# A change to a kernel

A Trainium2 kernel in raw Bass. Each change is traced through the code before it is run; then its result is given, and at the end why.

## The inputs

From the reference program:

~~~python
kernel_name = 'mk_adaln_d2_jaxref_r8_0a7223'
~~~

The reference program's inputs, by name, type and shape:

~~~text
L0_attn_x: float32 [4, 512, 256]
L0_attn_Wq: float32 [256, 256]
L0_attn_Wkv: float32 [32, 256]
L0_attn_Wo: float32 [256, 256]
L0_ffn_router_weight: float32 [64, 256]
L0_ffn_router_bias: float32 [64]
L0_ffn_expert_bias: float32 [64, 256]
L0_c: float32 [4, 256]
L0_wmod: float32 [256, 1536]
L1_attn_Wq: float32 [2048, 256]
L1_attn_Wk: float32 [2048, 256]
L1_attn_Wv: float32 [2048, 256]
L1_attn_Wo: float32 [256, 2048]
L1_attn_gq: float32 [128]
L1_attn_gk: float32 [128]
L1_ffn_lut: float32 [16]
L1_ffn_gate_idx: int32 [688, 256]
L1_ffn_up_idx: int32 [688, 256]
L1_ffn_down_idx: int32 [256, 688]
L1_c: float32 [4, 256]
L1_wmod: float32 [256, 1536]
~~~

## The kernel

This version passes the check below. Parts that the changes do not touch are left out, as marked.

~~~python
from contextlib import ExitStack
import concourse.bass as bass
from concourse import mybir
F32 = mybir.dt.float32
F32R = mybir.dt.float32r
BF16 = mybir.dt.bfloat16
I32 = mybir.dt.int32
ALU = mybir.AluOpType
ACT = mybir.ActivationFunctionType
AX = mybir.AxisListType
P = 128
NB = 4
SEQ = 512
QT = SEQ // P
D = 256
KT = D // P
NH = 16
HD0 = 16
HD1 = 128
HG = 4
NG = NH // HG
ITEMS = HG * QT
NE = 64
TOPK = 8
INTER = 688
MT = -(-INTER // P)
LAST = INTER - (MT - 1) * P
LUT = 16
NMOD = 6
SA, CA, GA, SB, CB, GB = range(NMOD)
EPS = 1e-5
NEWTON = 3
NEG = -1e30
Q_SLOT = (0, 0, 0, 1, 1, 2, 2, 1)
K_SLOT = (0, 1, 2, 0, 1, 0, 1, 2)
SLOTS = len(Q_SLOT)
LAG = 2
LAG1 = 3
SCORE_BANKS = (3, 4, 2)
ORDER = (0, 3, 1, 2)
class Chain:
    def __init__(self, eng, sem):
        self.eng, self.sem, self.base, self.n = eng, sem, 0, 0
    def begin(self, base):
        self.base, self.n = base, 0
    def step(self, ins):
        self.n += 1
        ins.then_inc(self.sem, 1)
        self.eng.wait_ge(self.sem, self.base + self.n)
def rsqrt(dve, ch, y, t, v):
    ch.step(dve.tensor_scalar(t.bitcast(I32), v.bitcast(I32), 1, None, ALU.arith_shift_right))
    ch.step(dve.tensor_scalar(y.bitcast(I32), t.bitcast(I32), -1.0, float(0x5F3759DF), ALU.mult, ALU.add))
    for _ in range(NEWTON):
        ch.step(dve.tensor_tensor(t, y, y, ALU.mult))
        ch.step(dve.scalar_tensor_tensor(out=t, in0=t, scalar=-0.5, in1=v, op0=ALU.mult, op1=ALU.mult))
        ch.step(dve.scalar_tensor_tensor(out=y, in0=t, scalar=1.5, in1=y, op0=ALU.add, op1=ALU.mult))
def f32(ap):
    return ap.bitcast(F32)
def build(nc, a, out):
    x_v = a["x"].rearrange("b (t p) d -> p (b t) d", p=P)
    out_v = out.rearrange("b (t p) d -> p (b t) d", p=P)
    q_parts = nc.dram_tensor("q_parts", (3, D, NB * SEQ), BF16).ap()
    h1_saved = nc.dram_tensor("h1_saved", (NB, P, 2 * KT * SEQ), F32).ap()
    wffn_saved = nc.dram_tensor("wffn_saved", (P, 2 * KT * INTER + MT * D), F32).ap()
    with ExitStack() as top:
        sems = {}
        def sem(name):
            if name not in sems:
                sems[name] = top.enter_context(nc.semaphore(name))
            return sems[name]
        def sb(stack, name, shape, dt=F32):
            return stack.enter_context(nc.sbuf_tensor(name, shape, dt))
        bank = [top.enter_context(nc.psum_tensor(f"bank{i}", [P, 512], F32)) for i in range(8)]
        x = sb(top, "x", [P, NB * QT, D])
        mod1 = sb(top, "mod1", [P, NB, NMOD, D])
        identf = sb(top, "identf", [P, P])
        identb = sb(top, "identb", [P, P], BF16)
        maskb = sb(top, "maskb", [P, P], BF16)
        pad = sb(top, "pad", [P, 32])
        hN = sb(top, "hN", [P, QT, D])
        hH = sb(top, "hH", [P, KT, SEQ], F32R)
        hL = sb(top, "hL", [P, KT, SEQ], F32R)
        stats = sb(top, "stats", [P, QT, 6])
        mv = sb(top, "mv", [P, QT, 2])
        sm = sb(top, "sm", [P, 4, 2 * ITEMS])
        negmax = sb(top, "negmax", [P, ITEMS])
        sums = sb(top, "sums", [P, ITEMS])
        rsum = sb(top, "rsum", [P, ITEMS])
        probs = sb(top, "probs", [P, 4, SEQ])
        ytmp = sb(top, "ytmp", [P, 2, D])
# ... lines 91 to 99 left out
        w0H = sb(s0, "w0H", [P, KT, W0N], F32R)
        w0L = sb(s0, "w0L", [P, KT, W0N], F32R)
        WQ, WK, WV, WO, WR = (slice(o, o + n) for o, n in
                              ((0, D), (D, P), (D + P, HD0), (D + P + HD0, D), (2 * D + P + HD0, NE)))
        ebias = sb(s0, "ebias", [NE, D])
        rbias = sb(s0, "rbias", [P, NE])
# ... lines 106 to 110 left out
        kst = sb(s0, "kst", [P, NB * SEQ], BF16)
        v0 = sb(s0, "v0", [P, NB * QT, HD0])
        qst = sb(s0, "qst", [P, NH * SEQ], BF16)
        pT0 = sb(s0, "pT0", [P, 2, SEQ])
        oTok = sb(s0, "oTok", [P, QT, D])
        oH0 = sb(s0, "oH0", [P, KT, SEQ], F32R)
        oL0 = sb(s0, "oL0", [P, KT, SEQ], F32R)
        lg = sb(s0, "lg", [P, QT, NE])
        ex = sb(s0, "ex", [P, QT, NE])
        rest = sb(s0, "rest", [P, QT, NE])
        top8 = sb(s0, "top8", [P, QT, TOPK])
        rsm = sb(s0, "rsm", [P, 4, QT])
        wT = sb(s0, "wT", [NE, SEQ])
# ... lines 124 to 157 left out
        def xb(b, t, n=1):
            return x[:, bass.ds(b * QT + t, n), :]
        def modb(l, b, c):
            return mod[l][:, bass.ds(b, 1), c, :]
        def mm3(pe, o, wH, wL, mH, mL, start, stop):
            pe.matmul(o, wL, mH, start=start, stop=False)
            pe.matmul(o, wH, mL, start=False, stop=False)
            return pe.matmul(o, wH, mH, start=False, stop=stop)
        class Norm:
# ... lines 167 to 169 left out
            def dve(self, dve, ch, b, r):
                vector_carrier(dve)
                for t in range(QT):
                    last = dve.bn_stats(stats[:, t, :], xb(b, t))
                ch.step(last)
                vector_carrier(dve)
                for t in range(QT):
                    last = dve.bn_aggr(mv[:, t, :], stats[:, t, :])
                ch.step(last)
                ch.step(dve.tensor_scalar(sm[:, 0, 0:QT], mv[:, :, 1], EPS, None, ALU.add))
                rsqrt(dve, ch, sm[:, 2, 0:QT], sm[:, 1, 0:QT], sm[:, 0, 0:QT])
                for t in range(QT):
                    last = dve.tensor_scalar(hN[:, t, :], xb(b, t), mv[:, t, 0:1], sm[:, 2, t:t + 1],
                                             ALU.subtract, ALU.mult)
                ch.step(last)
                m, s = modb(self.layer, b, self.c), modb(self.layer, b, self.s)
                ch.step(dve.tensor_tensor(hN[:, :, :], hN[:, :, :], m.to_broadcast([P, QT, D]), ALU.mult))
                dve.tensor_tensor(hN[:, :, :], hN[:, :, :], s.to_broadcast([P, QT, D]),
                                  ALU.add).then_inc(self.h, 1)
                for k in range(KT):
                    dve.wait_ge(self.hi, r * KT + k + 1)
                    dve.tensor_tensor(hL[:, k, :], bank[6 + k][:, :], f32(hH[:, k, :]),
                                      ALU.subtract).then_inc(self.lo, 1)
            def act(self, act, r, free):
                free()
                for k in range(KT):
                    act.wait_ge(self.tp, r * KT + k + 1)
                    act.activation(hH[:, k, :], bank[6 + k][:, :], ACT.Copy).then_inc(self.hi, 1)
            def pe(self, pe, r):
                pe.wait_ge(self.h, r + 1)
                for k in range(KT):
                    for t in range(QT):
                        last = pe.transpose(bank[6 + k][:, t * P:(t + 1) * P], hN[:, t, k * P:(k + 1) * P],
                                            identf[:, :])
                    last.then_inc(self.tp, 1)
            def wait_ready(self, pe, r):
                pe.wait_ge(self.lo, (r + 1) * KT)
        norm_a0 = Norm("norm_a0", 0, CA, SA)
        norm_f0 = Norm("norm_f0", 0, CB, SB)
        norm_a1 = Norm("norm_a1", 1, CA, SA)
# ... lines 210 to 219 left out
        q_loaded = sem("q_loaded")
        s0_pe, max0, exp0, t0_pe, ev0, pv0, oev0 = map(
            sem, ("scores0", "max0", "exp0", "turned0", "pT0_ready", "pv0", "o0_ready"))
        ot_pe, ot_hi, ot_lo, y0_pe, x0_add = map(sem, ("oT_pe", "oT_hi", "oT_lo", "y0_pe", "x0_added"))
        r_pe, r_nmax, r_exp, r_w, r_tp, r_wT, r_y, r_done = map(
            sem, ("route_pe", "route_max", "route_exp", "route_w", "route_tp", "route_wT", "route_y", "route_done"))
        h1_stored = sem("h1_stored")
# ... lines 227 to 235 left out
        y1_gated, rsum1 = sem("y1_gated"), sem("rsum1")
# ... lines 237 to 240 left out
        def vector_carrier(dve):
            dve.memset(pad[:, carriers[0]:carriers[0] + 1], 0.0)
            carriers[0] += 1
        def tensor_carrier(pe, o):
            pe.matmul(o, identb[:, :], identb[:, :], start=True, stop=True)
        block = top.enter_context(nc.Block())
        @block.sync
        def _(sp):
# ... lines 249 to 258 left out
            with sp.Fori(0, NB) as b:
                for m in range(KT):
                    sp.wait_ge(q_split, (b * KT + m + 1) * 3)
                    for i, part in enumerate((qhi, qmi, qlo)):
                        sp.dma_start(q_parts[i, m * P:(m + 1) * P, bass.ds(b * SEQ, SEQ)],
                                     part[:, m, :]).then_inc(q_stored, 16)
            sp.wait_ge(k_read, NB)
            sp.wait_ge(q_stored, NB * KT * 3 * 16)
            with sp.Fori(0, NB) as b:
                sp.wait_ge(s0_pe, b * NH * QT)
                for s, part in enumerate(Q_SLOT):
                    sp.dma_start(qst[s * HD0:(s + 1) * HD0, :].rearrange("d (h t) -> d h t", h=NH),
                                 q_parts[part].rearrange("(h d) t -> d h t", d=HD0)[:, :, bass.ds(b * SEQ, SEQ)]
                                 ).then_inc(q_loaded, 16)
                sp.wait_ge(norm_a1.lo, (b + 1) * KT)
                sp.dma_start(h1_saved[b, :, 0:KT * SEQ], f32(hH[:, :, :]).rearrange("p k t -> p (k t)")).then_inc(h1_stored, 16)
                sp.dma_start(h1_saved[b, :, KT * SEQ:], f32(hL[:, :, :]).rearrange("p k t -> p (k t)")).then_inc(h1_stored, 16)
            sp.wait_ge(h1_stored, NB * 32)
            sp.wait_ge(gat_dma, 4 * 16)
            sp.dma_start(gqk[:, 0:2], a["gqk"]).then_inc(gqk_ready, 16)
# ... lines 279 to 338 left out
        def _(act):
# ... lines 340 to 343 left out
            with act.Fori(0, NB) as b:
# ... lines 345 to 350 left out
                act.activation(v0[:, bass.ds(b * QT, QT), :], bank[3][:, 0:QT * HD0].rearrange("p (t d) -> p t d", d=HD0),
                               ACT.Copy).then_inc(v_read, 1)
            with act.Fori(0, NB) as b:
                with act.Fori(0, NG) as g:
                    it = b * NG + g
                    for i in range(ITEMS):
                        n = (i % QT + 1) * P
                        act.wait_ge(max0, it * ITEMS + i + 1)
                        act.wait_ge(t0_pe, it * ITEMS + max(i - 2, 0))
                        act.activation(probs[:, i % 3, 0:n], bank[i % 3][:, 0:n], ACT.Exp,
                                       bias=negmax[:, i:i + 1], accum_out=sums[:, i:i + 1]).then_inc(exp0, 1)
                for k in range(KT):
                    act.wait_ge(ot_pe, b * KT + k + 1)
                    act.wait_ge(y0_pe, b * 2)
                    act.activation(oH0[:, k, :], bank[k][:, :], ACT.Copy).then_inc(ot_hi, 1)
                norm_f0.act(act, b, lambda: act.wait_ge(h1_stored, b * 32))
                act.wait_ge(r_nmax, b + 1)
                for t in range(QT):
                    act.activation(ex[:, t, :], lg[:, t, :], ACT.Exp, bias=rsm[:, 0, t:t + 1],
                                   accum_out=rsm[:, 1, t:t + 1]).then_inc(r_exp, 1)
                act.wait_ge(r_tp, b + 1)
                act.activation(wT[:, :], bank[5][0:NE, :], ACT.Copy).then_inc(r_wT, 1)
                norm_a1.act(act, b, lambda: act.wait_ge(r_pe, b + 1))
            act.wait_ge(h1_stored, NB * 32)
            act.wait_ge(gqk_ready, 16)
            act.activation(gqk[:, 2:3], gqk[:, 0:1], ACT.Copy, scale=gqk[:, 1:2]).then_inc(gqk_ready, 1)
            act.wait_ge(gqk_ready, 17)
            act.activation(gqk[:, 2:3], gqk[:, 2:3], ACT.Copy, scale=HD1 ** -0.5).then_inc(gqk_ready, 1)
# ... lines 379 to 439 left out
        def _(dve):
# ... lines 441 to 473 left out
            with dve.Fori(0, NB) as b:
# ... lines 475 to 495 left out
                dve.scalar_tensor_tensor(out=kst[:, bass.ds(b * SEQ, SEQ)], in0=hb, scalar=kmask[:, 0:1], in1=lo,
                                         op0=ALU.mult, op1=ALU.add).then_inc(k_read, 1)
            assert ch.n == NA_STEPS, ch.n
            ch = chains[2]
            with dve.Fori(0, NB) as b:
                with dve.Fori(0, NG) as g:
                    it = b * NG + g
                    for s in range(ITEMS + LAG):
                        if s < ITEMS:
                            i, n = s, (s % QT + 1) * P
                            dve.wait_ge(s0_pe, it * ITEMS + i + 1)
                            dve.tensor_reduce(negmax[:, i:i + 1], bank[i % 3][:, 0:n], AX.X, ALU.max,
                                              negate=True).then_inc(max0, 1)
                        i = s - LAG
                        if i >= 0:
                            n = (i % QT + 1) * P
                            dve.wait_ge(t0_pe, it * ITEMS + i + 1)
                            dve.wait_ge(pv0, it * ITEMS + max(i - 1, 0))
                            dve.tensor_copy(pT0[:, i % 2, 0:n], bank[3 + i % 2][:, 0:n]).then_inc(ev0, 1)
                    dve.wait_ge(exp0, (it + 1) * ITEMS)
                    dve.reciprocal(rsum[:, :], sums[:, :]).then_inc(oev0, 1)
                    dve.wait_ge(oev0, it * 2 + 1)
                    dve.wait_ge(pv0, (it + 1) * ITEMS)
                    dve.wait_ge(ot_pe, b * KT)
                    dve.tensor_tensor(
                        oTok[:, :, bass.ds(g * HG * HD0, HG * HD0)].rearrange("p t (h d) -> p h t d", d=HD0),
                        bank[5][:, 0:ITEMS * HD0].rearrange("p (h t d) -> p h t d", h=HG, d=HD0),
                        rsum[:, :].rearrange("p (h t one) -> p h t one", h=HG, one=1).to_broadcast([P, HG, QT, HD0]),
                        ALU.mult).then_inc(oev0, 1)
                ch.begin(b * NB0_STEPS)
                for k in range(KT):
                    dve.wait_ge(ot_hi, b * KT + k + 1)
                    dve.tensor_tensor(oL0[:, k, :], bank[k][:, :], f32(oH0[:, k, :]), ALU.subtract).then_inc(ot_lo, 1)
                for t2 in range(2):
                    dve.wait_ge(y0_pe, b * 2 + t2 + 1)
                    ch.step(dve.tensor_tensor(ytmp[:, :, :], bank[2 + t2][:, :].rearrange("p (t d) -> p t d", d=D),
                                              modb(0, b, GA).to_broadcast([P, 2, D]), ALU.mult))
                    ch.step(dve.tensor_tensor(xb(b, 2 * t2, 2), xb(b, 2 * t2, 2), ytmp[:, :, :], ALU.add))
                norm_f0.dve(dve, ch, b, b)
                dve.wait_ge(r_pe, b + 1)
                ch.step(dve.tensor_tensor(lg[:, :, :], bank[4][:, 0:QT * NE].rearrange("p (t e) -> p t e", e=NE),
                                          rbias[:, :].rearrange("p (one e) -> p one e", one=1).to_broadcast([P, QT, NE]), ALU.add))
                dve.tensor_reduce(rsm[:, 0, :], lg[:, :, :], AX.X, ALU.max, negate=True).then_inc(r_nmax, 1)
                dve.wait_ge(r_exp, (b + 1) * QT)
                vector_carrier(dve)
                for t in range(QT):
                    last = dve.max(top8[:, t, :], ex[:, t, :])
                ch.step(last)
                vector_carrier(dve)
                for t in range(QT):
                    last = dve.match_replace(rest[:, t, :], top8[:, t, :], ex[:, t, :], 0.0)
                ch.step(last)
                ch.step(dve.tensor_tensor(ex[:, :, :], ex[:, :, :], rest[:, :, :], ALU.subtract))
                ch.step(dve.reciprocal(rsm[:, 2, :], rsm[:, 1, :]))
                ch.step(dve.tensor_reduce(rsm[:, 3, :], ex[:, :, :], AX.X, ALU.add))
                ch.step(dve.tensor_tensor(rsm[:, 3, :], rsm[:, 3, :], rsm[:, 2, :], ALU.mult))
                dve.tensor_tensor(ex[:, :, :], ex[:, :, :], rsm[:, 2, :].rearrange("p (t one) -> p t one", one=1).to_broadcast([P, QT, NE]),
                                  ALU.mult).then_inc(r_w, 1)
                dve.wait_ge(r_y, b + 1)
                for t in range(QT):
                    y = bank[t // 2][:, (t % 2) * D:(t % 2 + 1) * D]
                    ch.step(dve.scalar_tensor_tensor(out=hN[:, t, :], in0=hN[:, t, :], scalar=rsm[:, 3, t:t + 1], in1=y,
                                                     op0=ALU.mult, op1=ALU.add))
                ch.step(dve.tensor_tensor(hN[:, :, :], hN[:, :, :], modb(0, b, GB).to_broadcast([P, QT, D]), ALU.mult))
                dve.tensor_tensor(xb(b, 0, QT), xb(b, 0, QT), hN[:, :, :], ALU.add).then_inc(r_done, 1)
                dve.wait_ge(r_done, b + 1)
                norm_a1.dve(dve, ch, b, b)
            assert ch.n == NB0_STEPS, ch.n
            ch = chains[3]
            def add_y1(it, b):
                for t2 in range(2):
                    dve.wait_ge(y1_pe, it * 2 + t2 + 1)
                    dve.tensor_tensor(ytmp[:, :, :], bank[5 + t2][:, :].rearrange("p (t d) -> p t d", d=D),
                                      modb(1, b, GA).to_broadcast([P, 2, D]), ALU.mult).then_inc(y1_gated, 1)
                    dve.wait_ge(y1_gated, it * 2 + t2 + 1)
                    dve.tensor_tensor(xb(b, 2 * t2, 2), xb(b, 2 * t2, 2), ytmp[:, :, :], ALU.add).then_inc(x1_add, 1)
                    dve.wait_ge(x1_add, it * 2 + t2 + 1)
# ... lines 573 to 658 left out
        def _(pe):
# ... lines 660 to 696 left out
            with pe.Fori(0, NB) as b:
                with pe.Fori(0, NG) as g:
                    it = b * NG + g
                    pe.wait_ge(q_loaded, (b + 1) * SLOTS * 16)
                    pe.wait_ge(r_done, b)
                    for s in range(ITEMS + 3):
                        if s < ITEMS:
                            i, h, t = s, s // QT, s % QT
                            n = (t + 1) * P
                            pe.wait_ge(exp0, it * ITEMS + max(i - 2, 0))
                            pe.matmul(bank[i % 3][:, 0:n], qst[:, bass.ds((g * HG + h) * SEQ + t * P, P)],
                                      kst[:, bass.ds(b * SEQ, n)], start=True, stop=False)
                            pe.matmul(bank[i % 3][:, t * P:n], identb[:, :], maskb[:, :], start=False,
                                      stop=True).then_inc(s0_pe, 1)
                        i = s - LAG
                        if 0 <= i < ITEMS:
                            t = i % QT
                            pe.wait_ge(exp0, it * ITEMS + i + 1)
                            pe.wait_ge(ev0, it * ITEMS + max(i - 1, 0))
                            for k in range(t + 1):
                                last = pe.transpose(bank[3 + i % 2][:, k * P:(k + 1) * P],
                                                    probs[:, i % 3, k * P:(k + 1) * P], identf[:, :])
                            last.then_inc(t0_pe, 1)
                        i = s - LAG - 1
                        if i >= 0:
                            t = i % QT
                            pe.wait_ge(ev0, it * ITEMS + i + 1)
                            if i == 0:
                                pe.wait_ge(oev0, it * 2)
                            for k in range(t + 1):
                                last = pe.matmul(bank[5][:, i * HD0:(i + 1) * HD0], pT0[:, i % 2, k * P:(k + 1) * P],
                                                 v0[:, bass.ds(b * QT + k, 1), :], start=(k == 0), stop=(k == t))
                            last.then_inc(pv0, 1)
                pe.wait_ge(oev0, (b + 1) * NG * 2)
                for k in range(KT):
                    for t in range(QT):
                        last = pe.transpose(bank[k][:, t * P:(t + 1) * P], oTok[:, t, k * P:(k + 1) * P], identf[:, :])
                    last.then_inc(ot_pe, 1)
                pe.wait_ge(ot_lo, (b + 1) * KT)
                for t in range(QT):
                    rows = slice(t * P, (t + 1) * P)
                    for k in range(KT):
                        last = mm3(pe, bank[2 + t // 2][:, (t % 2) * D:(t % 2 + 1) * D], oH0[:, k, rows], oL0[:, k, rows],
                                   w0H[:, k, WO], w0L[:, k, WO], k == 0, k == KT - 1)
                    if t % 2:
                        last.then_inc(y0_pe, 1)
                norm_f0.pe(pe, b)
                norm_f0.wait_ready(pe, b)
                for t in range(QT):
                    rows = slice(t * P, (t + 1) * P)
                    for k in range(KT):
                        last = mm3(pe, bank[4][:, t * NE:(t + 1) * NE], hH[:, k, rows], hL[:, k, rows],
                                   w0H[:, k, WR], w0L[:, k, WR], k == 0, k == KT - 1)
                last.then_inc(r_pe, 1)
                pe.wait_ge(r_w, b + 1)
                tensor_carrier(pe, bank[5][:, 0:P])
                for t in range(QT):
                    last = pe.transpose(bank[5][0:NE, t * P:(t + 1) * P], ex[:, t, :], identf[:, :])
                last.then_inc(r_tp, 1)
                pe.wait_ge(r_wT, b + 1)
                for t in range(QT):
                    last = pe.matmul(bank[t // 2][:, (t % 2) * D:(t % 2 + 1) * D], wT[:, t * P:(t + 1) * P], ebias[:, :],
                                     start=True, stop=True)
                last.then_inc(r_y, 1)
                norm_a1.pe(pe, b)
                norm_a1.wait_ready(pe, b)
            def out_proj1(it):
                pe.wait_ge(o1_lo, (it + 1) * HG)
                for t in range(QT):
# ... lines 766 to 853 left out
RSQRT_STEPS = 2 + 3 * NEWTON
NORM_STEPS = 2 + 1 + RSQRT_STEPS + 1 + 1
NA_STEPS = NORM_STEPS + KT + 6
NB0_STEPS = 4 + NORM_STEPS + 1 + 2 + 4 + QT + 1 + NORM_STEPS
N1_STEPS = 5 + 1 + RSQRT_STEPS
N2_STEPS = NORM_STEPS + 2
def kernel(**inputs):
# ... lines 861 to 865 left out
    for s, part in enumerate(K_SLOT):
# ... lines 867 to 869 left out
    arrays = {
# ... lines 871 to 875 left out
        "wk0": np.tile(wk.T, (1, SLOTS)),
# ... lines 877 to 892 left out
    aps = {k: nc.dram_tensor(f"in_{k}", v.shape, mybir.dt.from_np(v.dtype), kind="ExternalInput").ap()
           for k, v in arrays.items()}
    out = nc.dram_tensor("out", (NB, SEQ, D), F32, kind="ExternalOutput").ap()
# ... lines 896 to 899 left out
~~~

## The check

Each version is built for the chip and then run in the instruction-level simulator with its race detector on. The run must end, and the outputs must be finite and agree with the reference within bounds. A version can fail by a data race, a semaphore race, a deadlock, NaN or inf, wrong values, a read of memory that it has not written, or a refusal by the build. The simulator fills memory that was never written with NaN and refuses most reads of bytes that still belong to an earlier tile. The race detector takes semaphore waits and drains, with what follows from them, as order. Queue order serves between TensorE's matmuls and transposes, except in the row-tile case below; on another engine it does not order a compute instruction's write after an earlier compute instruction's read, whatever the distance. It also counts as data races, when nothing orders them, two engines on one PSUM bank and 32-partition quadrant, reads included; two matmuls from different row tiles of one tiling mode into one bank and quadrant; and two Pool instructions in which different Q7 cores both read or both write the same 16 partitions, the cores being counted from each operand's start partition. A wait on an engine's compute instruction covers its earlier compute instructions. Most reads of SBUF or PSUM bytes last written under another tensor's name are refused, padding included.

## Change 1, to the kernel above

~~~diff
--- before.py
+++ after.py
@@ -20,6 +20,7 @@
 HG = 4
 NG = NH // HG
 ITEMS = HG * QT
+ITEMS0 = NH * QT
 NE = 64
 TOPK = 8
 INTER = 688
@@ -28,6 +29,7 @@
 LUT = 16
 NMOD = 6
 SA, CA, GA, SB, CB, GB = range(NMOD)
+NORM_PARTS = 6
 EPS = 1e-5
 NEWTON = 3
 NEG = -1e30
@@ -83,9 +85,9 @@
         stats = sb(top, "stats", [P, QT, 6])
         mv = sb(top, "mv", [P, QT, 2])
         sm = sb(top, "sm", [P, 4, 2 * ITEMS])
-        negmax = sb(top, "negmax", [P, ITEMS])
-        sums = sb(top, "sums", [P, ITEMS])
-        rsum = sb(top, "rsum", [P, ITEMS])
+        negmax = sb(top, "negmax", [P, ITEMS0])
+        sums = sb(top, "sums", [P, ITEMS0])
+        rsum = sb(top, "rsum", [P, ITEMS0])
         probs = sb(top, "probs", [P, 4, SEQ])
         ytmp = sb(top, "ytmp", [P, 2, D])
         s0 = ExitStack()
@@ -168,28 +170,37 @@
                 self.layer, self.c, self.s = layer, c, s
                 self.h, self.tp, self.hi, self.lo = (sem(f"{name}_{w}") for w in ("h", "tp", "hi", "lo"))
             def dve(self, dve, ch, b, r):
-                vector_carrier(dve)
-                for t in range(QT):
-                    last = dve.bn_stats(stats[:, t, :], xb(b, t))
-                ch.step(last)
-                vector_carrier(dve)
-                for t in range(QT):
-                    last = dve.bn_aggr(mv[:, t, :], stats[:, t, :])
-                ch.step(last)
-                ch.step(dve.tensor_scalar(sm[:, 0, 0:QT], mv[:, :, 1], EPS, None, ALU.add))
-                rsqrt(dve, ch, sm[:, 2, 0:QT], sm[:, 1, 0:QT], sm[:, 0, 0:QT])
-                for t in range(QT):
-                    last = dve.tensor_scalar(hN[:, t, :], xb(b, t), mv[:, t, 0:1], sm[:, 2, t:t + 1],
-                                             ALU.subtract, ALU.mult)
-                ch.step(last)
+                for part in range(NORM_PARTS):
+                    self.dve_part(part, dve, ch, b, r)
+            def dve_part(self, part, dve, ch, b, r):
                 m, s = modb(self.layer, b, self.c), modb(self.layer, b, self.s)
-                ch.step(dve.tensor_tensor(hN[:, :, :], hN[:, :, :], m.to_broadcast([P, QT, D]), ALU.mult))
-                dve.tensor_tensor(hN[:, :, :], hN[:, :, :], s.to_broadcast([P, QT, D]),
-                                  ALU.add).then_inc(self.h, 1)
-                for k in range(KT):
-                    dve.wait_ge(self.hi, r * KT + k + 1)
-                    dve.tensor_tensor(hL[:, k, :], bank[6 + k][:, :], f32(hH[:, k, :]),
-                                      ALU.subtract).then_inc(self.lo, 1)
+                if part == 0:
+                    vector_carrier(dve)
+                    for t in range(QT):
+                        last = dve.bn_stats(stats[:, t, :], xb(b, t))
+                    ch.step(last)
+                elif part == 1:
+                    vector_carrier(dve)
+                    for t in range(QT):
+                        last = dve.bn_aggr(mv[:, t, :], stats[:, t, :])
+                    ch.step(last)
+                    ch.step(dve.tensor_scalar(sm[:, 0, 0:QT], mv[:, :, 1], EPS, None, ALU.add))
+                    rsqrt(dve, ch, sm[:, 2, 0:QT], sm[:, 1, 0:QT], sm[:, 0, 0:QT])
+                elif part == 2:
+                    for t in range(QT):
+                        last = dve.tensor_scalar(hN[:, t, :], xb(b, t), mv[:, t, 0:1], sm[:, 2, t:t + 1],
+                                                 ALU.subtract, ALU.mult)
+                    ch.step(last)
+                elif part == 3:
+                    ch.step(dve.tensor_tensor(hN[:, :, :], hN[:, :, :], m.to_broadcast([P, QT, D]), ALU.mult))
+                elif part == 4:
+                    dve.tensor_tensor(hN[:, :, :], hN[:, :, :], s.to_broadcast([P, QT, D]),
+                                      ALU.add).then_inc(self.h, 1)
+                else:
+                    for k in range(KT):
+                        dve.wait_ge(self.hi, r * KT + k + 1)
+                        dve.tensor_tensor(hL[:, k, :], bank[6 + k][:, :], f32(hH[:, k, :]),
+                                          ALU.subtract).then_inc(self.lo, 1)
             def act(self, act, r, free):
                 free()
                 for k in range(KT):
@@ -217,12 +228,12 @@
         qkv_pe, q_scaled, q_split, q_stored, k_read, v_read = map(
             sem, ("qkv_pe", "q_scaled", "q_split", "q_stored", "k_read", "v_read"))
         dchain = [sem(f"dve_chain{i}") for i in range(6)]
-        q_loaded = sem("q_loaded")
+        q_loaded = [sem(f"q_loaded{g}") for g in range(NG)]
         s0_pe, max0, exp0, t0_pe, ev0, pv0, oev0 = map(
             sem, ("scores0", "max0", "exp0", "turned0", "pT0_ready", "pv0", "o0_ready"))
         ot_pe, ot_hi, ot_lo, y0_pe, x0_add = map(sem, ("oT_pe", "oT_hi", "oT_lo", "y0_pe", "x0_added"))
-        r_pe, r_nmax, r_exp, r_w, r_tp, r_wT, r_y, r_done = map(
-            sem, ("route_pe", "route_max", "route_exp", "route_w", "route_tp", "route_wT", "route_y", "route_done"))
+        r_pe, r_nmax, r_exp, r_w, r_tp, r_wT, r_y = map(
+            sem, ("route_pe", "route_max", "route_exp", "route_w", "route_tp", "route_wT", "route_y"))
         h1_stored = sem("h1_stored")
         gat, gat_dma = sem("gathered"), sem("gathered_dma")
         w1_loaded, w1_hi, w1_lo, h1_loaded, gqk_ready = map(
@@ -233,6 +244,7 @@
         s1_pe, max1, exp1, nrm1, t1_pe, ev1, pv1, o1_hi, o1_lo, y1_pe, x1_add = map(
             sem, ("scores1", "max1", "exp1", "normed1", "turned1", "pT1_ready", "pv1", "o1_hi", "o1_lo",
                   "y1_pe", "x1_added"))
+        rsum0 = sem("rsum0")
         y1_gated, rsum1 = sem("y1_gated"), sem("rsum1")
         f_loaded, f_zero, f_hi, f_lo = map(sem, ("f_loaded", "f_zero", "f_hi", "f_lo"))
         gu_pe, f_silu, f_h, f_hhi, f_hlo, y2_pe, x2_add, stored = map(
@@ -264,15 +276,17 @@
                                      part[:, m, :]).then_inc(q_stored, 16)
             sp.wait_ge(k_read, NB)
             sp.wait_ge(q_stored, NB * KT * 3 * 16)
-            with sp.Fori(0, NB) as b:
-                sp.wait_ge(s0_pe, b * NH * QT)
+            def load_q(b, g):
                 for s, part in enumerate(Q_SLOT):
-                    sp.dma_start(qst[s * HD0:(s + 1) * HD0, :].rearrange("d (h t) -> d h t", h=NH),
-                                 q_parts[part].rearrange("(h d) t -> d h t", d=HD0)[:, :, bass.ds(b * SEQ, SEQ)]
-                                 ).then_inc(q_loaded, 16)
-                sp.wait_ge(norm_a1.lo, (b + 1) * KT)
-                sp.dma_start(h1_saved[b, :, 0:KT * SEQ], f32(hH[:, :, :]).rearrange("p k t -> p (k t)")).then_inc(h1_stored, 16)
-                sp.dma_start(h1_saved[b, :, KT * SEQ:], f32(hL[:, :, :]).rearrange("p k t -> p (k t)")).then_inc(h1_stored, 16)
+                    sp.dma_start(qst[s * HD0:(s + 1) * HD0, g * HG * SEQ:(g + 1) * HG * SEQ].rearrange("d (h t) -> d h t", h=HG),
+                                 q_parts[part].rearrange("(h d) t -> d h t", d=HD0)[:, g * HG:(g + 1) * HG, bass.ds(b * SEQ, SEQ)]
+                                 ).then_inc(q_loaded[g], 16)
+            for g in range(NG):
+                load_q(0, g)
+            with sp.Fori(1, NB) as b:
+                for g in range(NG):
+                    sp.wait_ge(s0_pe, (b - 1) * ITEMS0 + (g + 1) * ITEMS)
+                    load_q(b, g)
             sp.wait_ge(h1_stored, NB * 32)
             sp.wait_ge(gat_dma, 4 * 16)
             sp.dma_start(gqk[:, 0:2], a["gqk"]).then_inc(gqk_ready, 16)
@@ -350,27 +364,42 @@
                 act.wait_ge(qkv_pe, (b + 1) * (KT + 2))
                 act.activation(v0[:, bass.ds(b * QT, QT), :], bank[3][:, 0:QT * HD0].rearrange("p (t d) -> p t d", d=HD0),
                                ACT.Copy).then_inc(v_read, 1)
-            with act.Fori(0, NB) as b:
-                with act.Fori(0, NG) as g:
-                    it = b * NG + g
-                    for i in range(ITEMS):
-                        n = (i % QT + 1) * P
-                        act.wait_ge(max0, it * ITEMS + i + 1)
-                        act.wait_ge(t0_pe, it * ITEMS + max(i - 2, 0))
-                        act.activation(probs[:, i % 3, 0:n], bank[i % 3][:, 0:n], ACT.Exp,
-                                       bias=negmax[:, i:i + 1], accum_out=sums[:, i:i + 1]).then_inc(exp0, 1)
-                for k in range(KT):
+            def after0(n, b):
+                if n in (3, 4):
+                    k = n - 3
                     act.wait_ge(ot_pe, b * KT + k + 1)
                     act.wait_ge(y0_pe, b * 2)
-                    act.activation(oH0[:, k, :], bank[k][:, :], ACT.Copy).then_inc(ot_hi, 1)
-                norm_f0.act(act, b, lambda: act.wait_ge(h1_stored, b * 32))
-                act.wait_ge(r_nmax, b + 1)
-                for t in range(QT):
-                    act.activation(ex[:, t, :], lg[:, t, :], ACT.Exp, bias=rsm[:, 0, t:t + 1],
-                                   accum_out=rsm[:, 1, t:t + 1]).then_inc(r_exp, 1)
-                act.wait_ge(r_tp, b + 1)
-                act.activation(wT[:, :], bank[5][0:NE, :], ACT.Copy).then_inc(r_wT, 1)
-                norm_a1.act(act, b, lambda: act.wait_ge(r_pe, b + 1))
+                    act.activation(oH0[:, k, :], bank[6 + k][:, :], ACT.Copy).then_inc(ot_hi, 1)
+                elif n == 20:
+                    norm_f0.act(act, b, lambda: act.wait_ge(h1_stored, b * 32))
+                elif n == 28:
+                    act.wait_ge(r_nmax, b + 1)
+                    for t in range(QT):
+                        act.activation(ex[:, t, :], lg[:, t, :], ACT.Exp, bias=rsm[:, 0, t:t + 1],
+                                       accum_out=rsm[:, 1, t:t + 1]).then_inc(r_exp, 1)
+                elif n == 37:
+                    act.wait_ge(r_tp, b + 1)
+                    act.activation(wT[:, :], bank[7][0:NE, :], ACT.Copy).then_inc(r_wT, 1)
+                elif n == 54:
+                    norm_a1.act(act, b, lambda: act.wait_ge(r_pe, b + 1))
+                elif n == 58:
+                    act.wait_ge(norm_a1.lo, (b + 1) * KT)
+                    act.dma_start(h1_saved[b, :, 0:KT * SEQ], f32(hH[:, :, :]).rearrange("p k t -> p (k t)")).then_inc(h1_stored, 16)
+                    act.dma_start(h1_saved[b, :, KT * SEQ:], f32(hL[:, :, :]).rearrange("p k t -> p (k t)")).then_inc(h1_stored, 16)
+            def attend0(b, after):
+                for i in range(ITEMS0):
+                    n = (i % QT + 1) * P
+                    act.wait_ge(max0, b * ITEMS0 + i + 1)
+                    act.wait_ge(t0_pe, b * ITEMS0 + max(i - 3, 0))
+                    act.activation(probs[:, i % 4, 0:n], bank[i % 3][:, 0:n], ACT.Exp,
+                                   bias=negmax[:, i:i + 1], accum_out=sums[:, i:i + 1]).then_inc(exp0, 1)
+                    if after is not None:
+                        after0(i, after)
+            attend0(0, None)
+            with act.Fori(1, NB) as b:
+                attend0(b, b - 1)
+            for n in range(ITEMS0):
+                after0(n, NB - 1)
             act.wait_ge(h1_stored, NB * 32)
             act.wait_ge(gqk_ready, 16)
             act.activation(gqk[:, 2:3], gqk[:, 0:1], ACT.Copy, scale=gqk[:, 1:2]).then_inc(gqk_ready, 1)
@@ -497,70 +526,98 @@
                                          op0=ALU.mult, op1=ALU.add).then_inc(k_read, 1)
             assert ch.n == NA_STEPS, ch.n
             ch = chains[2]
-            with dve.Fori(0, NB) as b:
-                with dve.Fori(0, NG) as g:
-                    it = b * NG + g
-                    for s in range(ITEMS + LAG):
-                        if s < ITEMS:
-                            i, n = s, (s % QT + 1) * P
-                            dve.wait_ge(s0_pe, it * ITEMS + i + 1)
-                            dve.tensor_reduce(negmax[:, i:i + 1], bank[i % 3][:, 0:n], AX.X, ALU.max,
-                                              negate=True).then_inc(max0, 1)
-                        i = s - LAG
-                        if i >= 0:
-                            n = (i % QT + 1) * P
-                            dve.wait_ge(t0_pe, it * ITEMS + i + 1)
-                            dve.wait_ge(pv0, it * ITEMS + max(i - 1, 0))
-                            dve.tensor_copy(pT0[:, i % 2, 0:n], bank[3 + i % 2][:, 0:n]).then_inc(ev0, 1)
-                    dve.wait_ge(exp0, (it + 1) * ITEMS)
-                    dve.reciprocal(rsum[:, :], sums[:, :]).then_inc(oev0, 1)
-                    dve.wait_ge(oev0, it * 2 + 1)
-                    dve.wait_ge(pv0, (it + 1) * ITEMS)
-                    dve.wait_ge(ot_pe, b * KT)
-                    dve.tensor_tensor(
-                        oTok[:, :, bass.ds(g * HG * HD0, HG * HD0)].rearrange("p t (h d) -> p h t d", d=HD0),
-                        bank[5][:, 0:ITEMS * HD0].rearrange("p (h t d) -> p h t d", h=HG, d=HD0),
-                        rsum[:, :].rearrange("p (h t one) -> p h t one", h=HG, one=1).to_broadcast([P, HG, QT, HD0]),
-                        ALU.mult).then_inc(oev0, 1)
-                ch.begin(b * NB0_STEPS)
-                for k in range(KT):
+            def after0(n, b):
+                if n == 0:
+                    ch.begin(b * NB0_STEPS)
+                elif n in (4, 5):
+                    k = n - 4
                     dve.wait_ge(ot_hi, b * KT + k + 1)
-                    dve.tensor_tensor(oL0[:, k, :], bank[k][:, :], f32(oH0[:, k, :]), ALU.subtract).then_inc(ot_lo, 1)
-                for t2 in range(2):
+                    dve.tensor_tensor(oL0[:, k, :], bank[6 + k][:, :], f32(oH0[:, k, :]), ALU.subtract).then_inc(ot_lo, 1)
+                elif n in (9, 10):
+                    t2 = n - 9
                     dve.wait_ge(y0_pe, b * 2 + t2 + 1)
-                    ch.step(dve.tensor_tensor(ytmp[:, :, :], bank[2 + t2][:, :].rearrange("p (t d) -> p t d", d=D),
+                    ch.step(dve.tensor_tensor(ytmp[:, :, :], bank[6 + t2][:, :].rearrange("p (t d) -> p t d", d=D),
                                               modb(0, b, GA).to_broadcast([P, 2, D]), ALU.mult))
                     ch.step(dve.tensor_tensor(xb(b, 2 * t2, 2), xb(b, 2 * t2, 2), ytmp[:, :, :], ALU.add))
-                norm_f0.dve(dve, ch, b, b)
-                dve.wait_ge(r_pe, b + 1)
-                ch.step(dve.tensor_tensor(lg[:, :, :], bank[4][:, 0:QT * NE].rearrange("p (t e) -> p t e", e=NE),
-                                          rbias[:, :].rearrange("p (one e) -> p one e", one=1).to_broadcast([P, QT, NE]), ALU.add))
-                dve.tensor_reduce(rsm[:, 0, :], lg[:, :, :], AX.X, ALU.max, negate=True).then_inc(r_nmax, 1)
-                dve.wait_ge(r_exp, (b + 1) * QT)
-                vector_carrier(dve)
-                for t in range(QT):
-                    last = dve.max(top8[:, t, :], ex[:, t, :])
-                ch.step(last)
-                vector_carrier(dve)
-                for t in range(QT):
-                    last = dve.match_replace(rest[:, t, :], top8[:, t, :], ex[:, t, :], 0.0)
-                ch.step(last)
-                ch.step(dve.tensor_tensor(ex[:, :, :], ex[:, :, :], rest[:, :, :], ALU.subtract))
-                ch.step(dve.reciprocal(rsm[:, 2, :], rsm[:, 1, :]))
-                ch.step(dve.tensor_reduce(rsm[:, 3, :], ex[:, :, :], AX.X, ALU.add))
-                ch.step(dve.tensor_tensor(rsm[:, 3, :], rsm[:, 3, :], rsm[:, 2, :], ALU.mult))
-                dve.tensor_tensor(ex[:, :, :], ex[:, :, :], rsm[:, 2, :].rearrange("p (t one) -> p t one", one=1).to_broadcast([P, QT, NE]),
-                                  ALU.mult).then_inc(r_w, 1)
-                dve.wait_ge(r_y, b + 1)
-                for t in range(QT):
-                    y = bank[t // 2][:, (t % 2) * D:(t % 2 + 1) * D]
-                    ch.step(dve.scalar_tensor_tensor(out=hN[:, t, :], in0=hN[:, t, :], scalar=rsm[:, 3, t:t + 1], in1=y,
-                                                     op0=ALU.mult, op1=ALU.add))
-                ch.step(dve.tensor_tensor(hN[:, :, :], hN[:, :, :], modb(0, b, GB).to_broadcast([P, QT, D]), ALU.mult))
-                dve.tensor_tensor(xb(b, 0, QT), xb(b, 0, QT), hN[:, :, :], ALU.add).then_inc(r_done, 1)
-                dve.wait_ge(r_done, b + 1)
-                norm_a1.dve(dve, ch, b, b)
-            assert ch.n == NB0_STEPS, ch.n
+                elif 11 <= n < 11 + NORM_PARTS - 1:
+                    norm_f0.dve_part(n - 11, dve, ch, b, b)
+                elif n == 21:
+                    norm_f0.dve_part(NORM_PARTS - 1, dve, ch, b, b)
+                elif n == 26:
+                    dve.wait_ge(r_pe, b + 1)
+                    ch.step(dve.tensor_tensor(lg[:, :, :], bank[6][:, 0:QT * NE].rearrange("p (t e) -> p t e", e=NE),
+                                              rbias[:, :].rearrange("p (one e) -> p one e", one=1).to_broadcast([P, QT, NE]), ALU.add))
+                    dve.tensor_reduce(rsm[:, 0, :], lg[:, :, :], AX.X, ALU.max, negate=True).then_inc(r_nmax, 1)
+                elif n == 30:
+                    dve.wait_ge(r_exp, (b + 1) * QT)
+                    vector_carrier(dve)
+                    for t in range(QT):
+                        last = dve.max(top8[:, t, :], ex[:, t, :])
+                    ch.step(last)
+                elif n == 31:
+                    vector_carrier(dve)
+                    for t in range(QT):
+                        last = dve.match_replace(rest[:, t, :], top8[:, t, :], ex[:, t, :], 0.0)
+                    ch.step(last)
+                elif n == 32:
+                    ch.step(dve.tensor_tensor(ex[:, :, :], ex[:, :, :], rest[:, :, :], ALU.subtract))
+                    ch.step(dve.reciprocal(rsm[:, 2, :], rsm[:, 1, :]))
+                elif n == 33:
+                    ch.step(dve.tensor_reduce(rsm[:, 3, :], ex[:, :, :], AX.X, ALU.add))
+                    ch.step(dve.tensor_tensor(rsm[:, 3, :], rsm[:, 3, :], rsm[:, 2, :], ALU.mult))
+                    dve.tensor_tensor(ex[:, :, :], ex[:, :, :], rsm[:, 2, :].rearrange("p (t one) -> p t one", one=1).to_broadcast([P, QT, NE]),
+                                      ALU.mult).then_inc(r_w, 1)
+                elif n == 40:
+                    dve.wait_ge(r_y, b + 1)
+                    for t in range(QT):
+                        y = bank[6 + t // 2][:, (t % 2) * D:(t % 2 + 1) * D]
+                        last = dve.scalar_tensor_tensor(out=hN[:, t, :], in0=hN[:, t, :], scalar=rsm[:, 3, t:t + 1], in1=y,
+                                                        op0=ALU.mult, op1=ALU.add)
+                    ch.step(last)
+                elif n == 41:
+                    ch.step(dve.tensor_tensor(hN[:, :, :], hN[:, :, :], modb(0, b, GB).to_broadcast([P, QT, D]), ALU.mult))
+                elif n == 42:
+                    ch.step(dve.tensor_tensor(xb(b, 0, QT), xb(b, 0, QT), hN[:, :, :], ALU.add))
+                elif 44 <= n < 44 + NORM_PARTS - 1:
+                    norm_a1.dve_part(n - 44, dve, ch, b, b)
+                elif n == 55:
+                    norm_a1.dve_part(NORM_PARTS - 1, dve, ch, b, b)
+                    assert ch.n == NB0_STEPS, ch.n
+            def attend0(b, after):
+                for s in range(ITEMS0 + LAG + 2):
+                    if s < ITEMS0:
+                        i, n = s, (s % QT + 1) * P
+                        dve.wait_ge(s0_pe, b * ITEMS0 + i + 1)
+                        dve.tensor_reduce(negmax[:, i:i + 1], bank[i % 3][:, 0:n], AX.X, ALU.max,
+                                          negate=True).then_inc(max0, 1)
+                    i = s - LAG
+                    if 0 <= i < ITEMS0:
+                        n = (i % QT + 1) * P
+                        dve.wait_ge(t0_pe, b * ITEMS0 + i + 1)
+                        dve.wait_ge(pv0, b * ITEMS0 + max(i - 1, 0))
+                        dve.tensor_copy(pT0[:, i % 2, 0:n], bank[3 + i % 2][:, 0:n]).then_inc(ev0, 1)
+                        if i % ITEMS == ITEMS - 1:
+                            of = slice(i + 1 - ITEMS, i + 1)
+                            dve.reciprocal(rsum[:, of], sums[:, of]).then_inc(rsum0, 1)
+                    i = s - LAG - 2
+                    if i >= 0 and i % ITEMS == ITEMS - 1:
+                        g, of = i // ITEMS, slice(i + 1 - ITEMS, i + 1)
+                        dve.wait_ge(rsum0, b * NG + g + 1)
+                        dve.wait_ge(pv0, b * ITEMS0 + i + 1)
+                        if g == 0:
+                            dve.wait_ge(ot_pe, b * KT)
+                        dve.tensor_tensor(
+                            oTok[:, :, g * HG * HD0:(g + 1) * HG * HD0].rearrange("p t (h d) -> p h t d", d=HD0),
+                            bank[5][:, 0:ITEMS * HD0].rearrange("p (h t d) -> p h t d", h=HG, d=HD0),
+                            rsum[:, of].rearrange("p (h t one) -> p h t one", h=HG, one=1).to_broadcast([P, HG, QT, HD0]),
+                            ALU.mult).then_inc(oev0, 1)
+                    if after is not None and s < ITEMS0:
+                        after0(s, after)
+            attend0(0, None)
+            with dve.Fori(1, NB) as b:
+                attend0(b, b - 1)
+            for n in range(ITEMS0):
+                after0(n, NB - 1)
             ch = chains[3]
             def add_y1(it, b):
                 for t2 in range(2):
@@ -694,72 +751,85 @@
                 last.then_inc(qkv_pe, 1)
             pe.wait_ge(k_read, NB)
             pe.wait_ge(v_read, NB)
-            with pe.Fori(0, NB) as b:
-                with pe.Fori(0, NG) as g:
-                    it = b * NG + g
-                    pe.wait_ge(q_loaded, (b + 1) * SLOTS * 16)
-                    pe.wait_ge(r_done, b)
-                    for s in range(ITEMS + 3):
-                        if s < ITEMS:
-                            i, h, t = s, s // QT, s % QT
-                            n = (t + 1) * P
-                            pe.wait_ge(exp0, it * ITEMS + max(i - 2, 0))
-                            pe.matmul(bank[i % 3][:, 0:n], qst[:, bass.ds((g * HG + h) * SEQ + t * P, P)],
-                                      kst[:, bass.ds(b * SEQ, n)], start=True, stop=False)
-                            pe.matmul(bank[i % 3][:, t * P:n], identb[:, :], maskb[:, :], start=False,
-                                      stop=True).then_inc(s0_pe, 1)
-                        i = s - LAG
-                        if 0 <= i < ITEMS:
-                            t = i % QT
-                            pe.wait_ge(exp0, it * ITEMS + i + 1)
-                            pe.wait_ge(ev0, it * ITEMS + max(i - 1, 0))
-                            for k in range(t + 1):
-                                last = pe.transpose(bank[3 + i % 2][:, k * P:(k + 1) * P],
-                                                    probs[:, i % 3, k * P:(k + 1) * P], identf[:, :])
-                            last.then_inc(t0_pe, 1)
-                        i = s - LAG - 1
-                        if i >= 0:
-                            t = i % QT
-                            pe.wait_ge(ev0, it * ITEMS + i + 1)
-                            if i == 0:
-                                pe.wait_ge(oev0, it * 2)
-                            for k in range(t + 1):
-                                last = pe.matmul(bank[5][:, i * HD0:(i + 1) * HD0], pT0[:, i % 2, k * P:(k + 1) * P],
-                                                 v0[:, bass.ds(b * QT + k, 1), :], start=(k == 0), stop=(k == t))
-                            last.then_inc(pv0, 1)
-                pe.wait_ge(oev0, (b + 1) * NG * 2)
-                for k in range(KT):
-                    for t in range(QT):
-                        last = pe.transpose(bank[k][:, t * P:(t + 1) * P], oTok[:, t, k * P:(k + 1) * P], identf[:, :])
-                    last.then_inc(ot_pe, 1)
-                pe.wait_ge(ot_lo, (b + 1) * KT)
-                for t in range(QT):
-                    rows = slice(t * P, (t + 1) * P)
+            def after0(n, b):
+                if n == 1:
+                    pe.wait_ge(oev0, (b + 1) * NG)
                     for k in range(KT):
-                        last = mm3(pe, bank[2 + t // 2][:, (t % 2) * D:(t % 2 + 1) * D], oH0[:, k, rows], oL0[:, k, rows],
-                                   w0H[:, k, WO], w0L[:, k, WO], k == 0, k == KT - 1)
-                    if t % 2:
-                        last.then_inc(y0_pe, 1)
-                norm_f0.pe(pe, b)
-                norm_f0.wait_ready(pe, b)
-                for t in range(QT):
-                    rows = slice(t * P, (t + 1) * P)
-                    for k in range(KT):
-                        last = mm3(pe, bank[4][:, t * NE:(t + 1) * NE], hH[:, k, rows], hL[:, k, rows],
-                                   w0H[:, k, WR], w0L[:, k, WR], k == 0, k == KT - 1)
-                last.then_inc(r_pe, 1)
-                pe.wait_ge(r_w, b + 1)
-                tensor_carrier(pe, bank[5][:, 0:P])
-                for t in range(QT):
-                    last = pe.transpose(bank[5][0:NE, t * P:(t + 1) * P], ex[:, t, :], identf[:, :])
-                last.then_inc(r_tp, 1)
-                pe.wait_ge(r_wT, b + 1)
-                for t in range(QT):
-                    last = pe.matmul(bank[t // 2][:, (t % 2) * D:(t % 2 + 1) * D], wT[:, t * P:(t + 1) * P], ebias[:, :],
-                                     start=True, stop=True)
-                last.then_inc(r_y, 1)
-                norm_a1.pe(pe, b)
-                norm_a1.wait_ready(pe, b)
+                        for t in range(QT):
+                            last = pe.transpose(bank[6 + k][:, t * P:(t + 1) * P], oTok[:, t, k * P:(k + 1) * P], identf[:, :])
+                        last.then_inc(ot_pe, 1)
+                elif n == 7:
+                    pe.wait_ge(ot_lo, (b + 1) * KT)
+                    for t in range(QT):
+                        rows = slice(t * P, (t + 1) * P)
+                        for k in range(KT):
+                            last = mm3(pe, bank[6 + t // 2][:, (t % 2) * D:(t % 2 + 1) * D], oH0[:, k, rows], oL0[:, k, rows],
+                                       w0H[:, k, WO], w0L[:, k, WO], k == 0, k == KT - 1)
+                        if t % 2:
+                            last.then_inc(y0_pe, 1)
+                elif n == 18:
+                    norm_f0.pe(pe, b)
+                elif n == 24:
+                    norm_f0.wait_ready(pe, b)
+                    for t in range(QT):
+                        rows = slice(t * P, (t + 1) * P)
+                        for k in range(KT):
+                            last = mm3(pe, bank[6][:, t * NE:(t + 1) * NE], hH[:, k, rows], hL[:, k, rows],
+                                       w0H[:, k, WR], w0L[:, k, WR], k == 0, k == KT - 1)
+                    last.then_inc(r_pe, 1)
+                elif n == 35:
+                    pe.wait_ge(r_w, b + 1)
+                    tensor_carrier(pe, bank[7][:, 0:P])
+                    for t in range(QT):
+                        last = pe.transpose(bank[7][0:NE, t * P:(t + 1) * P], ex[:, t, :], identf[:, :])
+                    last.then_inc(r_tp, 1)
+                elif n == 38:
+                    pe.wait_ge(r_wT, b + 1)
+                    for t in range(QT):
+                        last = pe.matmul(bank[6 + t // 2][:, (t % 2) * D:(t % 2 + 1) * D], wT[:, t * P:(t + 1) * P], ebias[:, :],
+                                         start=True, stop=True)
+                    last.then_inc(r_y, 1)
+                elif n == 52:
+                    norm_a1.pe(pe, b)
+            def attend0(b, after):
+                for s in range(ITEMS0 + LAG + 1):
+                    if s < ITEMS0:
+                        i, h, t = s, s // QT, s % QT
+                        n = (t + 1) * P
+                        if i % ITEMS == 0:
+                            pe.wait_ge(q_loaded[i // ITEMS], (b + 1) * SLOTS * 16)
+                        pe.wait_ge(exp0, b * ITEMS0 + max(i - 2, 0))
+                        pe.matmul(bank[i % 3][:, 0:n], qst[:, h * SEQ + t * P:h * SEQ + n],
+                                  kst[:, bass.ds(b * SEQ, n)], start=True, stop=False)
+                        pe.matmul(bank[i % 3][:, t * P:n], identb[:, :], maskb[:, :], start=False,
+                                  stop=True).then_inc(s0_pe, 1)
+                    i = s - LAG
+                    if 0 <= i < ITEMS0:
+                        t = i % QT
+                        pe.wait_ge(exp0, b * ITEMS0 + i + 1)
+                        pe.wait_ge(ev0, b * ITEMS0 + max(i - 1, 0))
+                        for k in range(t + 1):
+                            last = pe.transpose(bank[3 + i % 2][:, k * P:(k + 1) * P],
+                                                probs[:, i % 4, k * P:(k + 1) * P], identf[:, :])
+                        last.then_inc(t0_pe, 1)
+                    i = s - LAG - 1
+                    if i >= 0:
+                        t = i % QT
+                        pe.wait_ge(ev0, b * ITEMS0 + i + 1)
+                        if i % ITEMS == 0:
+                            pe.wait_ge(oev0, b * NG + i // ITEMS)
+                        c = i % ITEMS * HD0
+                        for k in range(t + 1):
+                            last = pe.matmul(bank[5][:, c:c + HD0], pT0[:, i % 2, k * P:(k + 1) * P],
+                                             v0[:, bass.ds(b * QT + k, 1), :], start=(k == 0), stop=(k == t))
+                        last.then_inc(pv0, 1)
+                    if after is not None and s < ITEMS0:
+                        after0(s, after)
+            attend0(0, None)
+            with pe.Fori(1, NB) as b:
+                attend0(b, b - 1)
+            for n in range(ITEMS0):
+                after0(n, NB - 1)
             def out_proj1(it):
                 pe.wait_ge(o1_lo, (it + 1) * HG)
                 for t in range(QT):
@@ -854,7 +924,7 @@
 RSQRT_STEPS = 2 + 3 * NEWTON
 NORM_STEPS = 2 + 1 + RSQRT_STEPS + 1 + 1
 NA_STEPS = NORM_STEPS + KT + 6
-NB0_STEPS = 4 + NORM_STEPS + 1 + 2 + 4 + QT + 1 + NORM_STEPS
+NB0_STEPS = 4 + NORM_STEPS + 1 + 2 + 4 + 3 + NORM_STEPS
 N1_STEPS = 5 + 1 + RSQRT_STEPS
 N2_STEPS = NORM_STEPS + 2
 def kernel(**inputs):
~~~

### Trace

1. Hunks in order.
- `ITEMS0 = 64`, `NORM_PARTS = 6`. `negmax`, `sums`, `rsum` go from 16 to 64 columns, 576 bytes per partition in all.
- `Norm.dve` is split into `dve_part` 0..5.
- `q_loaded` becomes four semaphores, `r_done` goes, `rsum0` comes.
- SP: `load_q` per batch and group. The h1 stores leave SP.
- ACT: `attend0` over 64 items, `probs[:, i % 4]`, previous batch's tail in `after0` slots. h1 stores move to ACT.
- DVE: same interleave. `oev0` rises once per group.
- PE: same interleave. Tail uses banks 6 and 7 only. `norm_a1.wait_ready` is removed.
- `NB0_STEPS`: `QT + 1` becomes 3.

2. Step count. A norm makes 1+1+1+11+1+1 = 16 steps, which is `NORM_STEPS`. Tail: 4 (n=9,10), 16, 1 (n=26), 2 (n=30,31), 2 (n=32), 2 (n=33), 3 (n=40..42), 16, total 46. The constant gives 4+16+1+2+4+3+16 = 46. `ch.begin(b * NB0_STEPS)` at n=0 matches; the assert holds in both traces.

3. Score banks. PE item i waits `exp0 >= b*64 + max(i-2,0)`, so exp i-3, last reader of bank i%3, is done. At the batch edge item 63 sits in bank 0 and item 0 returns there; the wait is b*64, all earlier exps. Exp follows `max0`, which follows the DVE reduce. No two engines share the bank.

4. `probs` with four slots, already allocated `[P, 4, SEQ]`. Exp i overwrites item i-4 and waits `t0_pe >= b*64 + i-3`, which is transpose i-4. For i=0..3 the wait is b*64. The PE reads `i % 4` too.

5. Banks 3/4 and `pT0`. Transpose i waits `ev0 >= i-1`, copy i-2. Copy i waits `pv0 >= i-1`, PV i-2. 64 is even, so parity carries over.

6. The reciprocal lost its `exp0` wait. Does it read `sums` too early? It follows the copy of item i, which waited `t0_pe >= b*64+i+1`; the PE issued that transpose after `pe.wait_ge(exp0, b*ITEMS0+i+1)`. Ordered through the PE. The next batch's exp into the same column waits on a later `max0`, which covers the reciprocal.

7. `rsum` rewritten by DVE after a DVE read: queue order does not serve there. The read increments `oev0`; for batch b-1 group 3 that reaches b*4, and the PE waits `oev0 >= b*NG` before PV 0 of batch b. The reciprocal at item 15 comes after `pv0 >= b*64+14`. Closed, and more so for earlier groups.

8. Bank 5. `oTok` multiply for group 0 is at DVE s=19, after `pv0 >= 16`. PV 16 is at PE s=19, after `oev0 >= 1`. Circular? DVE s=19 needs s0_pe 20, t0_pe 18 and pv0 16; scores 19 and transpose 17 precede PV 16 on the PE, and PV 15 was at s=18. It proceeds. Group 3 falls at s=67, and the range ends at 68.

9. `oTok` overwrite. Batch b, g=0 waits `ot_pe >= b*KT`; `after0(1, b-1)` at PE s=1 brings it exactly there. That PE slot waits `oev0 >= b*NG`, complete at DVE s=67 of the previous attend.

10. Banks 6/7 through the tail.
- Transposes n=1; ACT n=3,4; DVE n=4,5 after `ot_hi`.
- PE n=7 after `ot_lo`; DVE n=9,10 read after `y0_pe`.
- PE n=18 waits `norm_f0.h`, incremented at DVE n=15, after n=10.
- ACT 20, DVE 21, PE 24 after `lo`, DVE 26 reads bank 6.
- PE 35 after `r_w` writes bank 7; ACT 37 reads; PE 38 after `r_wT` writes 6 and 7. The bank 6 read of n=26 precedes `r_w`.
- DVE 40 after `r_y`; PE 52 after `norm_a1.h`; ACT 54, DVE 55.
No two users overlap.

11. The removed `norm_a1.wait_ready(pe, b)`: can `after0(1)` of the next batch overwrite banks 6/7 during n=55? Its `oev0 >= (b+1)*NG` is met by a DVE instruction at s=67, later than s=55; a wait covers earlier DVE work, and DVE n=55 itself waited for ACT's `hi`. Ordered.

12. SBUF tail buffers. `hH`: n=54 waits `r_pe`; batch b's n=20 waits `h1_stored >= b*32`, and both stores are issued at n=58 after `norm_a1.lo`. `hL` writes follow `hi`, so inherit those waits. `oH0` waits `y0_pe >= b*2`. `wT` waits `r_tp`, after earlier `r_y`. `ex`, `rsm[:,1]` wait `r_nmax`, after DVE's `r_y` wait. `hN` at n=40 comes after `r_y`; its four writes are disjoint and the last is stepped. `hN` at n=46 follows the stepped x add, and the next n=13 follows `hi`.

13. Query loads. Batch b, g waits `s0_pe >= (b-1)*64 + (g+1)*16`. For b=1, g=0 that is 16, so items 0..15 have read the slice. Those items followed `q_loaded[g] >= 128`, so no two rounds share a count. The slices are disjoint columns; 8 slots of 16 rows fill 128 partitions. A full 16 per DMA is the landing signal by the Trainium skill's DMA page.

14. Deadlock. PE main s needs ACT main s-2 and DVE main s-1 (main s at s=19,35,51, where the multiply sits). DVE main s needs PE main s up to its transposes; ACT main s needs DVE main s. Tail edges always go from a lower n to a higher: 1→3→4, 4→5→7→9, 15→18→20→21→24→26→28→30, 33→35→37→38→40, 48→52→54→55→58. Main steps need only tail slots before s, so there is no cycle. The drained tail keeps the same order.

15. h1 stores from ACT: HWDGE serves SP and ACT, so the queue is legal. `h1_saved[b, ...]` gets `b - 1` as an expression, then the integer 3; both lie in 0..3.

16. `vector_carrier` advances a column of `pad` (32 wide) per traced call. The tail is now traced twice, so 12 calls instead of 6, and other callers are left out. The full total cannot be formed. Layer 1's use of the widened `sums`/`rsum`, and any other use of `r_done`, are also left out. None is shown to fail.

17. After the tail, the next PE phase no longer has the `norm_a1.lo` wait. Its first lines are left out. SP still waits `h1_stored >= NB*32`, which implies `norm_a1.lo`.

18. Weighing: no printed line leaves an access unordered. The riskiest new access is the PE's `oTok` transposes into banks 6/7 at n=1, closed by `pe.wait_ge(oev0, (b + 1) * NG)`. What remains is the carrier columns and the unseen layer 1 lines. The forecast is a pass.

Verdict before the run: it passes the check (chance of passing: 82 in 100).

### Result

The version passed the check.

## Why change 1 passed

A near version failed with a semaphore race:

~~~text
SemaphoreRace: PE (I-4334) waits for semaphore $142 q_loaded >= 128, which can be met by SP (I-118) (incremented it to 16), SP (I-119) (incremented it to 32), SP (I-120) (incremented it to 48), SP (I-121) (incremented it to 64), SP (I-122) (incremented it to 80), SP (I-123) (incremented it to 96), SP (I-124) (incremented it to 112), SP (I-125) (incremented it to 128) and also by SP (I-123) (incremented it to 96), SP (I-124) (incremented it to 112), SP (I-125) (incremented it to 128), SP (I-126) (incremented it to 144), SP (I-127) (incremented it to 160), SP (I-128) (incremented it to 176), SP (I-129) (incremented it to 192), SP (I-130) (incremented it to 208): on hardware the wait may pass a [cut]
~~~

From that version to this one:

~~~diff
--- before.py
+++ after.py
@@ -229,10 +229,10 @@
             sem, ("qkv_pe", "q_scaled", "q_split", "q_stored", "k_read", "v_read"))
         dchain = [sem(f"dve_chain{i}") for i in range(6)]
-        q_loaded = sem("q_loaded")
+        q_loaded = [sem(f"q_loaded{g}") for g in range(NG)]
         s0_pe, max0, exp0, t0_pe, ev0, pv0, oev0 = map(
             sem, ("scores0", "max0", "exp0", "turned0", "pT0_ready", "pv0", "o0_ready"))
         ot_pe, ot_hi, ot_lo, y0_pe, x0_add = map(sem, ("oT_pe", "oT_hi", "oT_lo", "y0_pe", "x0_added"))
-        r_pe, r_nmax, r_exp, r_w, r_tp, r_wT, r_y, r_done = map(
-            sem, ("route_pe", "route_max", "route_exp", "route_w", "route_tp", "route_wT", "route_y", "route_done"))
+        r_pe, r_nmax, r_exp, r_w, r_tp, r_wT, r_y = map(
+            sem, ("route_pe", "route_max", "route_exp", "route_w", "route_tp", "route_wT", "route_y"))
         h1_stored = sem("h1_stored")
         gat, gat_dma = sem("gathered"), sem("gathered_dma")
@@ -281,5 +281,5 @@
                     sp.dma_start(qst[s * HD0:(s + 1) * HD0, g * HG * SEQ:(g + 1) * HG * SEQ].rearrange("d (h t) -> d h t", h=HG),
                                  q_parts[part].rearrange("(h d) t -> d h t", d=HD0)[:, g * HG:(g + 1) * HG, bass.ds(b * SEQ, SEQ)]
-                                 ).then_inc(q_loaded, 16)
+                                 ).then_inc(q_loaded[g], 16)
             for g in range(NG):
                 load_q(0, g)
@@ -798,5 +798,5 @@
                         n = (t + 1) * P
                         if i % ITEMS == 0:
-                            pe.wait_ge(q_loaded, (b * NG + i // ITEMS + 1) * SLOTS * 16)
+                            pe.wait_ge(q_loaded[i // ITEMS], (b + 1) * SLOTS * 16)
                         pe.wait_ge(exp0, b * ITEMS0 + max(i - 2, 0))
                         pe.matmul(bank[i % 3][:, 0:n], qst[:, h * SEQ + t * P:h * SEQ + n],
~~~

The place most likely to break is the query load, now cut into four groups. For batch 0, SP runs `load_q(0, g)` for all four groups with no wait between them, so 32 DMAs can be in flight.

In the near version they all raised one `q_loaded`, and PE waited for 128 before group 0's scores. The message shows the mix. The 128 can come from I-118 to I-125, which are group 0's eight loads. It can also come from a set that ends with I-126 to I-130, five loads past those eight. On a chip the wait could then pass with part of group 0's `qst` slice not landed.

The rule comes from the message and from the Trainium skill's DMA page: DMAs in flight on one semaphore can fill each other's count.

Here `.then_inc(q_loaded[g], 16)` and `pe.wait_ge(q_loaded[i // ITEMS], (b + 1) * SLOTS * 16)` give each group its own count: 8 × 16 = 128 per batch, and nothing else adds to it. A group's next round is held by `sp.wait_ge(s0_pe, (b - 1) * ITEMS0 + (g + 1) * ITEMS)`, which is reached only after PE has passed the earlier wait.

The kernel before the change used one semaphore safely. PE waited for all eight of a batch's loads, and the next batch's waited on `s0_pe`.

The trace in hindsight. The forecast was right. Step 13 decided it: 8 loads × 16 = 128 per round, and a reload only after `s0_pe` shows that the group's scores were issued past their wait. It did not spell out that the four groups of batch 0 are in flight together, which is the exposure of the near version; step 18 named the `oTok` transposes as the riskiest access instead. Steps 16 and 17 rested on left-out lines: the remaining columns of `pad`, layer 1's use of the widened buffers, and PE's next phase. The pass settles these for the checker.

To carry over. When one batch of DMA loads is split into groups that are issued without waits between them, check whether the groups share a completion semaphore: a wait for the first group's count can be met by increments of a later one.
